# A change to a kernel

A Trainium2 kernel in raw Bass. Each change is traced through the code before it is run; then its result is given, and at the end why.

## The inputs

From the reference program:

~~~python
kernel_name = 'mk_audio_tower_d1_tok_audfeat512_r4_056e57'
~~~

The reference program's inputs, by name, type and shape:

~~~text
x: float32 [64, 64, 7]
L0_tok_W: float32 [128, 4680]
L0_tok_b: float32 [128]
L0_attn_w_qkv: float32 [1536, 128]
L0_attn_u_qkv: float32 [128]
L0_attn_sigma_qkv: float32 []
L0_attn_w_out: float32 [128, 512]
L0_attn_b_out: float32 [128]
L0_attn_u_out: float32 [512]
L0_attn_sigma_out: float32 []
L0_attn_temperature: float32 []
L0_ffn_gate_w: float32 [8, 128]
L0_ffn_w1: float32 [8, 512, 128]
L0_ffn_w2: float32 [8, 128, 512]
L0_ffn_w3: float32 [8, 512, 128]
L0_ffn_sw1: float32 [512, 128]
L0_ffn_sw2: float32 [128, 512]
~~~

## The kernel

This version passes the check below. Parts that the changes do not touch are left out, as marked.

~~~python
from contextlib import ExitStack
import concourse.bass as bass
from concourse import mybir
F32 = mybir.dt.float32
F32R = mybir.dt.float32r
BF16 = mybir.dt.bfloat16
I32 = mybir.dt.int32
U32 = mybir.dt.uint32
ALU = mybir.AluOpType
ACT = mybir.ActivationFunctionType
AX = mybir.AxisListType.X
P = 128
SEQS, LEN, CHANNELS = 64, 64, 8
TILES = SEQS * LEN // P
DIM = 128
HEADS, HEAD_DIM = 8, 64
PAIRS = HEADS // 2
INNER = HEADS * HEAD_DIM
EXPERTS, HIDDEN = 8, 512
HC = HIDDEN // P
SORTED = TILES + EXPERTS - 1
ROW = DIM + 1
C2 = CHANNELS * CHANNELS
C3 = C2 * CHANNELS
LOW = 1 + CHANNELS + C2
UC = C3 // P
EPS = 1e-5
NO_TOKEN = 1 << 20
GROUP = 4
GROUPS = TILES // GROUP
FILL = SORTED // 3
SMALL_STEPS, NORM_STEPS, ROUTE_STEPS = 15, 11, 21
SQUARED_STEP = 7
def spread(ap, axis, shape):
    return ap.unsqueeze(axis).to_broadcast(shape)
def build(nc, x_next, x_prev, w_low, w_high, tok_b, wqkv_t, wqkv, u_qkv, wout_t, wout, u_out, b_out,
          scalars, gate_t, w13_t, w2_t, sw1_t, sw2_t, square, mask_c, steps, out):
    with ExitStack() as ctx:
        def sb(name, shape, dt=F32):
            return ctx.enter_context(nc.sbuf_tensor(name, shape, dt))
        def sem(name):
            return ctx.enter_context(nc.semaphore(name))
# ... lines 43 to 46 left out
        w13 = sb("w13", [P, EXPERTS, 2 * HIDDEN])
# ... lines 48 to 54 stand in the diff
                yield flat[:, at:at + size]
                at += size
        in_c = TILES * CHANNELS
        whigh_in, wqkvT_in, wqkv_sb, wlow_in = parts(
            w13[:].rearrange("p e n -> p (e n)"), UC * CHANNELS * DIM, 3 * INNER, 3 * INNER, CHANNELS * DIM)
# ... lines 60 to 67 stand in the diff
        fill = fill.rearrange("p (t r) -> p t r", r=ROW)
        t3, t4 = (t.rearrange("p (t c) -> p t c", c=CHANNELS) for t in (t3, t4))
        uq = sb("uq", [P, 1])
        woutT = sb("woutT", [P, PAIRS, DIM])
        uo = sb("uo", [P, PAIRS])
        bout = sb("bout", [P, DIM])
# ... lines 74 to 84 stand in the diff
        rev_expert = stepc[:, 0:EXPERTS]
        tile_edges = stepc[:, EXPERTS:EXPERTS + TILES]
        tile_index = stepc[:, EXPERTS + TILES:]
        v = sb("v", [P, TILES, CHANNELS])
        vh = sb("vh", [P, TILES, CHANNELS])
        levels = sb("levels", [P, TILES * (LOW + C2)])
# ... lines 91 to 98 stand in the diff
        utl = sb("utl", [P, UC, P], F32R)
        lowth = sb("lowth", [LOW, P], F32R)
        lowtl = sb("lowtl", [LOW, P], F32R)
        z = sb("z", [P, CHANNELS, DIM])
# ... lines 103 to 122 stand in the diff
        powers = sb("powers", [P, 2])
# ... lines 124 to 131 left out
        fac = sb("fac", [P, 8])
        def taker(*hosts):
            parts = [[t, 0] for t in hosts]
            def take(*shape):
                size = 1
                for n in shape:
                    size *= n
                for part in parts:
                    flat, at = part
                    if at + size <= flat.shape[1]:
                        part[1] = at + size
                        ap = flat[:, at:at + size]
                        names = "abcd"[:len(shape)]
                        if len(shape) == 1:
                            return ap
                        return ap.rearrange(f"p ({' '.join(names)}) -> p {' '.join(names)}",
# ... lines 148 to 161 stand in the diff
        best = sb("best", [P, 2, TILES])
        tot = late(EXPERTS, TILES)
# ... lines 164 to 168 left out
        pos_f = late(TILES)
        pos = sb("pos", [P, TILES], U32)
# ... lines 171 to 183 stand in the diff
        ids = sb("ids", [P, SORTED], U32)
        rowsT = late(2, P)
        act = late_wide(2, HIDDEN)
# ... lines 187 to 196 stand in the diff
        filled, fill_sent = sem("fill_written"), sem("fill_sent")
        consts_cast = sem("consts_cast")
# ... lines 199 to 220 stand in the diff
        rooted = [sem("ln1_rooted"), sem("ln2_rooted")]
        powers_set = sem("powers_set")
# ... lines 223 to 229 stand in the diff
        out_sent = [sem(f"out_sent{n}") for n in range(GROUPS)]
# ... lines 231 to 239 left out
        def _(sp):
# ... lines 241 to 249 left out
            sp.dma_start(wqkvT_in, wqkv_t).then_inc(ld_att, 16)
            sp.dma_start(woutT[:], wout_t).then_inc(ld_att, 16)
            sp.dma_start(bout[:], b_out).then_inc(ld_att, 16)
            sp.dma_start(gateT[:], gate_t).then_inc(ld_att, 16)
            sp.dma_start(wqkv_sb, wqkv).then_inc(ld_sn, 16)
            sp.dma_start(wout_sb, wout).then_inc(ld_sn, 16)
            sp.dma_start(uq[:], u_qkv).then_inc(ld_sn, 16)
# ... lines 257 to 270 stand in the diff
                sp.dma_start(x2T_dram[:, bass.ds(t * P, P)], x2t[:]).then_inc(x2T_sent, 16)
# ... lines 272 to 276 left out
            sp.wait_ge(x2T_sent, 16 * 2 * GROUP)
# ... lines 278 to 295 left out
            with sp.Fori(2, SORTED - 2, 2) as j:
                for k in range(2):
                    sp.wait_ge(rT_psum, j + (k - 1))
                    sp.wait_ge(id_kept, j + (k - 1))
                    sp.dma_start(rows[:, k, :], sorted_rows[bass.ds((j + k) * P, P), :]).then_inc(rows_in[k], 16)
# ... lines 301 to 304 left out
        def _(pool):
# ... lines 306 to 314 stand in the diff
            def level3(s, first=False):
                if not first:
                    pool.wait_ge(u4_psum, s)
                shape = [P, 1, C2, CHANNELS]
# ... lines 319 to 374 stand in the diff
            pool.wait_ge(x2_kept, TILES)
# ... lines 376 to 382 left out
            for j in range(SORTED):
                pool.wait_ge(y_done, j + 1)
                nc.gpsimd.indirect_dma_start(
                    out=out[:, :], out_offset=bass.IndirectOffsetOnAxis(ap=ids[:, j:j + 1], axis=0),
                    in_=y[:, j % 2, :], in_offset=None, bounds_check=TILES * P - 1, oob_is_err=False,
                    compute_op=ALU.add).then_inc(y_sent[j % 2], 16)
# ... lines 389 to 391 left out
        def _(a):
            A = nc.scalar
            for c in range(UC):
                a.wait_ge(ld_sig[c], 16)
# ... lines 396 to 408 stand in the diff
                A.copy(low_tile[:], low[:, bass.ds(s, 1), :].rearrange("p o a -> p (o a)")).then_inc(low_ready, 1)
            def features_hi(s):
                a.wait_ge(u4_psum, s + 1)
                A.copy(uth[:].rearrange("p c t -> p (c t)"), B[0][:]).then_inc(u4_hi, 1)
# ... lines 413 to 419 stand in the diff
                    a.wait_ge(x2T_sent, 16 * t)
                A.copy(x2t[:], B[4][:, 0:P]).then_inc(x2T_sb, 1)
            def keep_x2(t):
# ... lines 423 to 469 stand in the diff
            with a.Fori(2, TILES - 3) as i:
                iteration(i, True, True)
# ... lines 472 to 476 left out
            def x_group_hi(g, k, first=False):
                if not first:
# ... lines 479 to 494 stand in the diff
                    x_group_hi(g + (k + 1), 1 - k)
                    gelus(g + k, k)
# ... lines 497 to 502 left out
            def rows_transposed(j, k):
                a.wait_ge(rT_psum, j + 1)
                nc.scalar.copy(rowsT[:, k, :], B[0][:, 0:P]).then_inc(rT_sb, 1)
# ... lines 506 to 527 left out
        def _(d):
# ... lines 529 to 555 left out
            for n in range(TILES // per):
                s2 = B[2 + n][:].rearrange("p (t c) -> p t c", c=C2)
                ts = slice(n * per, (n + 1) * per)
                for into in (low[:, ts, 1 + CHANNELS:LOW], g3[:, ts, :]):
# ... lines 560 to 567 stand in the diff
                return V.tensor_tensor(out_, x_, hi.bitcast(F32), ALU.subtract).then_inc(done, 1)
            for c in range(UC):
                d.wait_ge(w_hi, c + 1)
# ... lines 571 to 578 stand in the diff
                nonlocal n_norm
# ... lines 580 to 582 left out
            d.wait_ge(norm_mm, 1)
            nstep(V.tensor_copy(wu[:], B[6][:, 0:nq + 1]))
            d.wait_ge(norm_mm, 2)
# ... lines 586 to 608 left out
            def layer_norm(n, done, t, src, dst):
# ... lines 610 to 614 left out
                V.tensor_scalar(rstd[:, n, 0:1], meanvar[:, n, 1:2], EPS, None, ALU.add).then_inc(done, 1)
                d.wait_ge(rooted[n], t + 1)
                return V.tensor_scalar(dst, src, meanvar[:, n, 0:1], rstd[:, n, 1:2], ALU.subtract, ALU.mult)
            def weigh(s, half, first=False):
# ... lines 619 to 625 stand in the diff
            def tile_h(t):
                return one(h[:, bass.ds(t, 1), :])
            def first_norm(t):
                d.wait_ge(h_psum, t + 1)
                V.tensor_tensor(tile_h(t), B[3][:, P:P + DIM], tokb[:], ALU.add).then_inc(h_read, 1)
                d.wait_ge(h_read, t + 1)
                carry()
# ... lines 633 to 646 stand in the diff
                    .then_inc(h2_done, 1)
            def second_norm(t, first=False):
                if not first:
                    d.wait_ge(x2_kept, t)
                    d.wait_ge(x2T_psum, t)
                d.wait_ge(h2_done, t + 1)
                carry()
                layer_norm(1, ln2, t, tile_h(t), x2n[:]).then_inc(x2_ready, 1)
# ... lines 655 to 692 stand in the diff
# ... lines 693 to 695 left out
            x_lo(0)
# ... lines 697 to 714 stand in the diff
                remainder(xgl[k], xg_in[:, k, :], xgh[:, k, :], xg_lo)
# ... lines 716 to 736 left out
            last = incl[:, :, TILES - 1]
# ... lines 738 to 755 left out
            rstep(V.tensor_tensor(upt[:], spread(end_t, 1, se), spread(tile_index, 2, se), ALU.is_le))
# ... lines 757 to 785 stand in the diff
                d.wait_ge(rows_in[k], (j - k) * 8 + 16)
                V.tensor_copy(ids[:, bass.ds(j, 1)], rows[:, k, DIM:ROW].bitcast(U32)).then_inc(id_kept, 1)
            def gate(j, k):
                d.wait_ge(silu_done, j + 1)
                V.tensor_tensor(hid[:, k, :], act[:, k, :], B[2 + 2 * k][:], ALU.mult).then_inc(hid_done, 1)
# ... lines 791 to 808 left out
        def _(pe):
            T = nc.tensor
            def mm(out_, lhsT, rhs, start=True, stop=True):
# ... lines 812 to 817 stand in the diff
            pe.wait_ge(small, 3)
            per = 512 // C2
            for n in range(TILES // per):
                last = mm(B[2 + n][:], before, e2[:, n * per:(n + 1) * per, :].rearrange("p t c -> p (t c)"))
# ... lines 822 to 827 stand in the diff
            for c in range(PAIRS):
                last = mm(B[6][:, nq:nq + 1], woutT[:, c, :], uo[:, c:c + 1], c == 0, c == PAIRS - 1)
            last.then_inc(norm_mm, 1)
# ... lines 831 to 833 left out
            for c in range(PAIRS):
                last = mm(B[7][:, 1 + c:2 + c], wout_sb[:, col(c)], wu[:, nq:nq + 1])
# ... lines 836 to 850 stand in the diff
                    if not first:
                        pe.wait_ge(z_sb, 2 * s - 1)
                    pe.wait_ge(u4_hi, 2 * s + 2)
                    pe.wait_ge(u4_lo, 2 * s + 2)
                for n in range(lo, hi):
                    half_, c = divmod(n, UC + 1)
                    bank, cols = B[1 + half_][:], col(half_, 512)
                    if c < UC:
                        uh, ul, wh_, wl_ = uth[:, c, :], utl[:, c, :], whigh[:, 0, c, cols], whigh[:, 1, c, cols]
                    else:
                        uh, ul, wh_, wl_ = lowth[:], lowtl[:], wlow[:, 0, cols], wlow[:, 1, cols]
                    mm(bank, uh, wh_, c == 0, False)
                    mm(bank, uh, wl_, False, False)
                    last = mm(bank, ul, wh_, False, c == UC)
# ... lines 865 to 878 stand in the diff
                return mm(out_, lhs[1], rhs[0], False, True)
            def x2_columns(t):
                pe.wait_ge(x2_ready, t + 1)
                T.transpose(B[4][:, 0:P], x2n[:], ident).then_inc(x2T_psum, 1)
# ... lines 883 to 977 stand in the diff
            features(2, 1)
# ... lines 979 to 983 left out
            iteration(TILES - 1, False, False, False)
# ... lines 985 to 991 stand in the diff
                    if not first:
                        pe.wait_ge(gelu_done, g * HC + (c + 1 - HC))
# ... lines 994 to 1008 stand in the diff
            mm(B[6][:, 0:TILES * EXPERTS], below, oh[:].rearrange("p t e -> p (t e)"))
            mm(B[7][:, 0:TILES * EXPERTS], ones, oh[:].rearrange("p t e -> p (t e)")).then_inc(rank_psum, 1)
# ... lines 1011 to 1138 left out
~~~

## The check

Each version is built for the chip and then run in the instruction-level simulator with its race detector on. The run must end, and the outputs must be finite and agree with the reference within bounds. A version can fail by a data race, a semaphore race, a deadlock, NaN or inf, wrong values, a read of memory that it has not written, or a refusal by the build. The simulator fills memory that was never written with NaN and refuses most reads of bytes that still belong to an earlier tile.

## Change 1, to the kernel above

~~~diff
--- before.py
+++ after.py
@@ -48,7 +48,8 @@
         whigh = sb("whigh", [P, 2, UC, CHANNELS * DIM], F32R)
         wlow = sb("wlow", [LOW, 2, CHANNELS * DIM], F32R)
         tokb = sb("tokb", [P, DIM])
-        wqkvT = sb("wqkvT", [P, 2, 3 * INNER], F32R)
+        qkw = sb("qkw", [P, HEADS, DIM])
+        vow = sb("vow", [P, 2, HEADS * DIM], F32R)
         def parts(flat, *sizes):
             at = 0
             for size in sizes:
@@ -60,8 +61,8 @@
         whigh_in = whigh_in.rearrange("p (c n) -> p c n", c=UC)
         wqkv_sb = wqkv_sb.rearrange("p (c d) -> p c d", d=DIM)
         wlow_in = wlow_in[0:LOW, :]
-        e2, xn_in, xp_in, wout_sb, sw1_in, sw2_in = parts(
-            h[:].rearrange("p t d -> p (t d)"), TILES * C2, in_c, in_c, INNER, HIDDEN, HIDDEN)
+        e2, xn_in, xp_in, wout_sb, sw1_in = parts(
+            h[:].rearrange("p t d -> p (t d)"), TILES * C2, in_c, in_c, INNER, HIDDEN)
         e2 = e2.rearrange("p (t a) -> p t a", a=C2)
         xn_in, xp_in = (t.rearrange("p (t c) -> p t c", c=CHANNELS) for t in (xn_in, xp_in))
         fill, t3, t4 = parts(x2[:].rearrange("p t r -> p (t r)"), FILL * ROW, in_c, in_c)
@@ -74,11 +75,9 @@
         scal = sb("scal", [P, 3])
         gateT = sb("gateT", [P, EXPERTS])
         sw1 = sb("sw1", [P, 2, HIDDEN], F32R)
-        sw2 = sb("sw2", [P, 2, HC, DIM], F32R)
+        sw2 = sb("sw2", [P, HC, DIM])
         sq = sb("sq", [P, 5, P])
         ident, before, upto, below, ones = (sq[:, n, :] for n in range(5))
-        before_r = sb("before_r", [P, P], F32R)
-        upto_r = sb("upto_r", [P, P], F32R)
         ident_b = sb("ident_b", [P, P], BF16)
         mask = sb("mask", [P, C3], BF16)
         stepc = sb("stepc", [P, EXPERTS + TILES + SORTED])
@@ -91,8 +90,6 @@
         low = levels[:, 0:TILES * LOW].rearrange("p (t a) -> p t a", a=LOW)
         g3 = levels[:, TILES * LOW:].rearrange("p (t a) -> p t a", a=C2)
         e3 = sb("e3", [P, C3])
-        e3h = sb("e3h", [P, C3], F32R)
-        e3l = sb("e3l", [P, C3], F32R)
         g4 = sb("g4", [P, C3])
         low_tile = sb("low_tile", [P, LOW])
         uth = sb("uth", [P, UC, P], F32R)
@@ -103,20 +100,16 @@
         maskf = z[:].rearrange("p c d -> p (c d)")[:, 0:C3]
         z4 = sb("z4", [P, 4, DIM])
         z1 = sb("z1", [P, DIM])
-        z1h = sb("z1h", [P, DIM], F32R)
-        z1l = sb("z1l", [P, DIM], F32R)
         xn = sb("xn", [P, DIM])
+        xT = sb("xT", [P, P])
         xTh = sb("xTh", [P, P], F32R)
         xTl = sb("xTl", [P, P], F32R)
-        qz = sb("qz", [P, PAIRS, 2, 2, LEN])
-        kT = sb("kT", [P, PAIRS, P])
-        vv = sb("vv", [P, HEADS, HEAD_DIM + 1])
+        xqk = sb("xqk", [P, PAIRS, 2, 2, LEN])
+        xvo = sb("xvo", [P, HEADS, DIM])
         rowmax = sb("rowmax", [P, HEADS])
         prob = sb("prob", [P, HEADS, LEN])
-        rinv = sb("rinv", [P, HEADS])
+        rinv = sb("rinv", [P, 2, HEADS])
         pz = sb("pz", [P, PAIRS, 2, 2, LEN])
-        on = sb("on", [P, HEADS, HEAD_DIM])
-        oT = sb("oT", [P, PAIRS, P])
         stats = sb("stats", [P, 2, 6])
         meanvar = sb("meanvar", [P, 2, 2])
         rstd = sb("rstd", [P, 2, 2])
@@ -148,14 +141,12 @@
                                             **dict(zip(names, shape)))
                 raise AssertionError("no room")
             return take
-        def flat4(t):
-            return t[:].rearrange("p a b c d -> p (a b c d)")
         tail = sb("tail", [P, 2 * HIDDEN])[:]
-        late = taker(levels[:, EXPERTS * HC * DIM:], e3[:], g4[:], vv[:].rearrange("p a b -> p (a b)"),
-                     on[:].rearrange("p a b -> p (a b)"), oT[:].rearrange("p a b -> p (a b)"),
-                     kT[:].rearrange("p a b -> p (a b)"), prob[:].rearrange("p a b -> p (a b)"),
-                     z4[:].rearrange("p a b -> p (a b)"))
-        late_wide = taker(z[:].rearrange("p c d -> p (c d)"), flat4(qz), flat4(pz), tail)
+        late = taker(levels[:, EXPERTS * HC * DIM:], e3[:], g4[:], xvo[:].rearrange("p a b -> p (a b)"),
+                     prob[:].rearrange("p a b -> p (a b)"), z4[:].rearrange("p a b -> p (a b)"))
+        wide = (z[:].rearrange("p c d -> p (c d)"), xqk[:].rearrange("p a b c d -> p (a b c d)"),
+                pz[:].rearrange("p a b c d -> p (a b c d)"), tail)
+        late_wide = taker(*wide)
         w2 = levels[:, 0:EXPERTS * HC * DIM].rearrange("p (e c d) -> p e c d", e=EXPERTS, c=HC)
         oh = late(TILES, EXPERTS)
         pick = late(TILES, EXPERTS)
@@ -171,13 +162,10 @@
         upt = late(SORTED, EXPERTS)
         exp_f = late(SORTED)
         exp_i = sb("exp_i", [P, SORTED], I32)
-        wh = whigh[:].rearrange("p s c n -> p (s c n)")
-        half = HC * GROUP * P
-        ghh = [wh[:, (2 * k) * half:(2 * k + 1) * half].rearrange("p (c t) -> p c t", c=HC) for k in range(2)]
-        ghl = [wh[:, (2 * k + 1) * half:(2 * k + 2) * half].rearrange("p (c t) -> p c t", c=HC) for k in range(2)]
-        gelu = late_wide(2, GROUP * P)
+        gelu_take = taker(*wide)
+        gelu = [[gelu_take(GROUP * P) for c in range(HC)] for k in range(2)]
         xg_in = sb("xg_in", [P, 2, GROUP * P])
-        late_r = taker(wqkvT[:].rearrange("p s n -> p (s n)"))
+        late_r = taker(vow[:].rearrange("p s n -> p (s n)"))
         xgh = late_r(2, GROUP * P)
         xgl = [late_r(GROUP * P), uth[:].rearrange("p c t -> p (c t)")]
         rows = late(2, ROW)
@@ -187,10 +175,7 @@
         hid = late_wide(2, HIDDEN)
         hidT = late_wide(2, HC, P)
         y = late(2, DIM)
-        b56 = ctx.enter_context(nc.psum_tensor("bank56", [P, 2, 512], F32))
-        B = {n: ctx.enter_context(nc.psum_tensor(f"bank{n}", [P, 512], F32)) for n in (0, 1, 2, 3, 4, 7)}
-        B[5], B[6] = b56[:, 0, :], b56[:, 1, :]
-        heads_out = b56[:, :, 0:4 * (HEAD_DIM + 1)].rearrange("p b (h e) -> p b h e", h=4)
+        B = [ctx.enter_context(nc.psum_tensor(f"bank{n}", [P, 512], F32)) for n in range(8)]
         ld_x, ld_c, ld_sn, ld_att, ld_ffn, ld_sw = (
             sem(f"loaded_{n}") for n in ("x", "const", "norms", "attention", "experts", "shared"))
         ld_sig = [sem(f"loaded_signature{c}") for c in range(UC + 1)]
@@ -199,22 +184,21 @@
         pads_zeroed = sem("pads_zeroed")
         ids_written = sem("ids_written")
         w_hi, w_lo = sem("signature_weights_hi"), sem("signature_weights_lo")
-        q_hi, q_lo = sem("qkv_weights_hi"), sem("qkv_weights_lo")
+        ww_psum, ww_hi, ww_lo, qkw_sb = (sem("weight_products_psum"), sem("value_out_weights_hi"),
+                                         sem("value_out_weights_lo"), sem("query_key_weights"))
         sw_hi, sw_lo = sem("shared_weights_hi"), sem("shared_weights_lo")
         small, s1_psum, s2_psum = sem("small_levels"), sem("s1_psum"), sem("s2_psum")
         norm_root, norm_mm, norm_step, exp_temp = (sem("norm_root"), sem("norm_matmul"), sem("norm_step"),
                                                    sem("exp_temperature"))
-        e3_ready, e3_hi, e3_lo, low_ready = sem("e3_ready"), sem("e3_hi"), sem("e3_lo"), sem("low_ready")
+        e3_ready, low_ready = sem("e3_ready"), sem("low_ready")
         u4_psum, u4_hi, u4_lo = sem("u4_psum"), sem("u4_hi"), sem("u4_lo")
         y_psum, z_sb, tree, h_psum, h_read = sem("y_psum"), sem("z_sb"), sem("tree"), sem("h_psum"), sem("h_read")
         ln1, ln2, xn_ready, xT_psum = sem("ln1"), sem("ln2"), sem("xn_ready"), sem("xT_psum")
         xT_hi, xT_lo = sem("xT_hi"), sem("xT_lo")
-        q_psum, k_psum, v_psum = sem("q_psum"), sem("k_psum"), sem("v_psum")
-        q_sb, k_sb, v_sb = sem("q_sb"), sem("k_sb"), sem("v_sb")
+        g_psum, g_sb, vo_psum, vo_sb = sem("xqk_psum"), sem("xqk_sb"), sem("xvo_psum"), sem("xvo_sb")
         s_psum, soft, shifted, exp_done = sem("scores_psum"), sem("row_max"), sem("shifted"), sem("exp_done")
+        summed, normalised = sem("row_sums"), sem("probabilities")
         p_psum, pA_sb, pB_sb = sem("probT_psum"), sem("probT_first_seq"), sem("probT_second_seq")
-        o_psum, o_inv, on_ready, oT_psum, o_sb = (sem("o_psum"), sem("o_inverse"), sem("o_normalised"),
-                                                  sem("oT_psum"), sem("o_sb"))
         h_biased, att_psum, h2_done = sem("h_biased"), sem("attention_psum"), sem("h2_done")
         x2_ready, x2T_psum, x2T_sb, x2_kept = sem("x2_ready"), sem("x2T_psum"), sem("x2T_sb"), sem("x2_kept")
         lg_psum, lg_sb = sem("logits_psum"), sem("logits_sb")
@@ -223,7 +207,6 @@
         route, rank_psum, pos_ready, scattered = (sem("route_step"), sem("rank_psum"), sem("pos_ready"),
                                                   sem("scattered"))
         xg_hi, xg_lo, gelu_done = sem("x_group_hi"), sem("x_group_lo"), sem("gelu_done")
-        gh_hi, gh_lo = sem("gelu_hi"), sem("gelu_lo")
         up_psum, down_psum, added = sem("up_psum"), sem("down_psum"), sem("added")
         x2T_sent = sem("x2T_sent")
         xg_loaded = [sem(f"x_group_loaded{n}") for n in range(2)]
@@ -257,14 +240,14 @@
             sp.dma_start(uo[:], u_out).then_inc(ld_sn, 16)
             sp.dma_start(scal[:], scalars).then_inc(ld_sn, 16)
             sp.dma_start(sw1_in, sw1_t).then_inc(ld_sw, 16)
-            sp.dma_start(sw2_in.rearrange("p (c d) -> p c d", c=HC), sw2_t).then_inc(ld_sw, 16)
+            sp.dma_start(sw2[:], sw2_t).then_inc(ld_sw, 16)
             sp.wait_ge(filled, 1)
             for n in range(SORTED // FILL):
                 sp.dma_start(sorted_rows[n * FILL * P:(n + 1) * FILL * P, :].rearrange("(t p) r -> p t r", p=P),
                              fill).then_inc(fill_sent, 16)
             sp.wait_ge(w_lo, UC + 1)
-            sp.wait_ge(q_lo, 1)
             sp.wait_ge(norm_mm, 2)
+            sp.wait_ge(ww_psum, 4)
             sp.dma_start(w13[:], w13_t).then_inc(ld_ffn, 16)
             def spill(t):
                 sp.wait_ge(x2T_sb, t + 1)
@@ -306,9 +289,7 @@
             nc.gpsimd.memset(powers[:, 0:1], -0.5).then_inc(powers_set, 1)
             nc.gpsimd.memset(powers[:, 1:2], 0.5).then_inc(powers_set, 1)
             pool.wait_ge(powers_set, 2)
-            nc.gpsimd.memset(qz[:], 0.0).then_inc(pads_zeroed, 1)
             nc.gpsimd.memset(pz[:], 0.0).then_inc(pads_zeroed, 1)
-            nc.gpsimd.memset(vv[:, :, HEAD_DIM:], 1.0).then_inc(pads_zeroed, 1)
             nc.gpsimd.memset(fill[:, :, 0:DIM], 0.0)
             nc.gpsimd.memset(fill[:, :, DIM:ROW].bitcast(I32), NO_TOKEN).then_inc(filled, 1)
             G = nc.gpsimd
@@ -319,56 +300,41 @@
                 def by3(t):
                     return t[:].rearrange("p (o a c) -> p o a c", o=1, c=CHANNELS)
                 G.tensor_tensor(by3(e3), spread(low[:, bass.ds(s, 1), 1 + CHANNELS:LOW], 3, shape),
-                                spread(v[:, bass.ds(s, 1), :], 2, shape), ALU.mult).then_inc(e3_ready, 1)
+                                spread(v[:, bass.ds(s, 1), :], 2, shape), ALU.mult)
                 G.tensor_tensor(by3(g4), spread(g3[:, bass.ds(s, 1), :], 3, shape),
-                                spread(vh[:, bass.ds(s, 1), :], 2, shape), ALU.mult)
-            def level3_rest(s):
-                pool.wait_ge(e3_hi, s + 1)
-                G.tensor_tensor(e3l[:], e3[:], e3h[:].bitcast(F32), ALU.subtract).then_inc(e3_lo, 1)
+                                spread(vh[:, bass.ds(s, 1), :], 2, shape), ALU.mult).then_inc(e3_ready, 1)
             def add_channels(s):
                 pool.wait_ge(z_sb, 2 * s + 2)
                 G.tensor_tensor(z4[:], z[:, 0:4, :], z[:, 4:8, :], ALU.add).then_inc(tree, 1)
-                pool.wait_ge(tree, 5 * s + 1)
+                pool.wait_ge(tree, 3 * s + 1)
                 G.tensor_tensor(z4[:, 0:2, :], z4[:, 0:2, :], z4[:, 2:4, :], ALU.add).then_inc(tree, 1)
-                pool.wait_ge(tree, 5 * s + 2)
+                pool.wait_ge(tree, 3 * s + 2)
                 G.tensor_tensor(z1[:], z4[:, 0, :], z4[:, 1, :], ALU.add).then_inc(tree, 1)
-                G.tensor_tensor(z1h[:], z4[:, 0, :], z4[:, 1, :], ALU.add).then_inc(tree, 1)
-                pool.wait_ge(tree, 5 * s + 4)
-                G.tensor_tensor(z1l[:], z1[:], z1h[:].bitcast(F32), ALU.subtract).then_inc(tree, 1)
             def root(n, done, t):
                 pool.wait_ge(done, 3 * t + 3)
                 G.tensor_tensor(rstd[:, n, 1:2], rstd[:, n, 0:1], powers[:, 0:1], ALU.pow) \
                     .then_inc(rooted[n], 1)
-            def iteration(i, f, acc, prev=True):
+            def iteration(i, f, acc):
+                if acc:
+                    add_channels(i + 1)
+                    root(0, ln1, i + 1)
                 if f:
                     level3(i + 3)
-                if prev:
-                    root(1, ln2, i - 1)
-                if acc:
-                    add_channels(i + 1)
-                if f:
-                    level3_rest(i + 3)
-                if acc:
-                    root(0, ln1, i + 1)
+                root(1, ln2, i)
             pool.wait_ge(small, SMALL_STEPS)
             level3(0, True)
             pool.wait_ge(norm_step, SQUARED_STEP)
             G.tensor_tensor(fac[:, 2:4], fac[:, 2:4], powers[:, 1:2].to_broadcast([P, 2]), ALU.pow) \
                 .then_inc(norm_root, 1)
-            level3_rest(0)
             level3(1)
-            level3_rest(1)
             add_channels(0)
             root(0, ln1, 0)
             level3(2)
-            level3_rest(2)
-            iteration(0, True, True, False)
-            with pool.Fori(1, TILES - 3) as i:
+            with pool.Fori(0, TILES - 3) as i:
                 iteration(i, True, True)
             iteration(TILES - 3, False, True)
             iteration(TILES - 2, False, True)
             iteration(TILES - 1, False, False)
-            root(1, ln2, TILES - 1)
             nc.gpsimd.iota(x2[:, :, DIM:ROW].bitcast(I32), pattern=[[P, TILES], [1, 1]], base=0,
                            channel_multiplier=1).then_inc(ids_written, 1)
             pool.wait_ge(pos_ready, 1)
@@ -396,13 +362,11 @@
                 A.copy(whigh[:, 0, c, :], whigh_in[:, c, :]).then_inc(w_hi, 1)
             a.wait_ge(ld_sig[UC], 16)
             A.copy(wlow[:, 0, :], wlow_in).then_inc(w_hi, 1)
-            a.wait_ge(ld_att, 64)
-            A.copy(wqkvT[:, 0, :], wqkvT_in).then_inc(q_hi, 1)
+            a.wait_ge(ww_psum, 4)
+            for n in range(2):
+                A.copy(vow[:, 0, n * 512:(n + 1) * 512], B[5 - 5 * n][:]).then_inc(ww_hi, 1)
             a.wait_ge(ld_sn, 80)
             A.activation(fac[:, 0:1], scal[:, 2:3], ACT.Exp).then_inc(exp_temp, 1)
-            def level3_hi(s):
-                a.wait_ge(e3_ready, s + 1)
-                A.copy(e3h[:], e3[:]).then_inc(e3_hi, 1)
             def low_features(s, first=False):
                 if not first:
                     a.wait_ge(u4_psum, s)
@@ -413,7 +377,8 @@
                 A.copy(lowth[:], B[3][0:LOW, 0:P]).then_inc(u4_hi, 1)
             def x_hi(t):
                 a.wait_ge(xT_psum, t + 1)
-                A.copy(xTh[:], B[4][:, 0:P]).then_inc(xT_hi, 1)
+                A.copy(xTh[:], B[3][:, 2 * P:3 * P]).then_inc(xT_hi, 1)
+                A.copy(xT[:], B[3][:, 2 * P:3 * P]).then_inc(xT_hi, 1)
             def x2_transposed(t, first=False):
                 a.wait_ge(x2T_psum, t + 1)
                 if not first:
@@ -423,47 +388,40 @@
                 a.wait_ge(x2_ready, t + 1)
                 A.copy(x2[:, bass.ds(t, 1), 0:DIM].rearrange("p o d -> p (o d)"), x2n[:]).then_inc(x2_kept, 1)
             def iteration(i, f, acc, prev=True, second=False):
-                a.wait_ge(q_psum, i + 1)
-                for half_ in range(2):
-                    part = slice(half_ * HEAD_DIM, (half_ + 1) * HEAD_DIM)
-                    A.activation(qz[part, :, :, half_, :],
-                                 B[5][part, :].rearrange("p (c s q) -> p c s q", c=PAIRS, s=2),
-                                 ACT.Copy, scale=fac[part, 1:2]).then_inc(q_sb, 1)
-                a.wait_ge(v_psum, i + 1)
-                A.copy(vv[:, :, 0:HEAD_DIM], B[7][:].rearrange("p (h e) -> p h e", h=HEADS)).then_inc(v_sb, 1)
+                for n in range(2):
+                    a.wait_ge(g_psum, 2 * i + (n + 1))
+                    A.activation(xqk[:, 2 * n:2 * n + 2].rearrange("p c s h q -> p (c s h q)"), B[5 + n][:],
+                                 ACT.Copy, scale=fac[:, 1:2]).then_inc(g_sb, 1)
+                for n in range(2):
+                    a.wait_ge(vo_psum, 2 * i + (n + 1))
+                    A.copy(xvo[:, 4 * n:4 * n + 4, :].rearrange("p h d -> p (h d)"), B[7 - 2 * n][:]) \
+                        .then_inc(vo_sb, 1)
                 if f:
-                    level3_hi(i + 3)
                     low_features(i + 3)
+                if prev:
+                    keep_x2(i - 1)
                 a.wait_ge(shifted, i + 1)
                 A.activation(prob[:], prob[:], ACT.Exp).then_inc(exp_done, 1)
-                if prev:
-                    keep_x2(i - 1)
+                if acc:
+                    x_hi(i + 1)
                 a.wait_ge(p_psum, i + 1)
                 A.copy(pz[0:LEN, :, :, 0, :],
-                       B[5][0:LEN, :].rearrange("k (c h q) -> k c h q", c=PAIRS, h=2)).then_inc(pA_sb, 1)
+                       B[6][0:LEN, :].rearrange("k (c h q) -> k c h q", c=PAIRS, h=2)).then_inc(pA_sb, 1)
                 if prev:
                     x2_transposed(i - 1, second)
-                a.wait_ge(oT_psum, i + 1)
-                A.copy(oT[:].rearrange("p c t -> p (c t)"), B[7][:]).then_inc(o_sb, 1)
-                if acc:
-                    x_hi(i + 1)
                 if f:
                     features_hi(i + 3)
-            level3_hi(0)
             low_features(0, True)
-            level3_hi(1)
             features_hi(0)
             low_features(1)
             a.wait_ge(norm_step, NORM_STEPS)
-            a.wait_ge(pads_zeroed, 3)
+            a.wait_ge(pads_zeroed, 1)
             x_hi(0)
             features_hi(1)
-            level3_hi(2)
             low_features(2)
             features_hi(2)
             a.wait_ge(ld_sw, 32)
             A.copy(sw1[:, 0, :], sw1_in).then_inc(sw_hi, 1)
-            A.copy(sw2[:, 0, :, :].rearrange("p c d -> p (c d)"), sw2_in).then_inc(sw_hi, 1)
             a.wait_ge(fill_sent, 16 * (SORTED // FILL))
             iteration(0, True, True, False)
             iteration(1, True, True, True, True)
@@ -479,16 +437,16 @@
                     a.wait_ge(up_psum, (g - 1) * HC)
                 a.wait_ge(xg_loaded[k], (g - k) * 8 + 16)
                 A.copy(xgh[:, k, :], xg_in[:, k, :]).then_inc(xg_hi, 1)
-            def gelus(g, k):
+            def gelus(g, k, first=False):
+                if not first:
+                    a.wait_ge(down_psum, g - 1)
                 for c in range(HC):
                     a.wait_ge(up_psum, g * HC + (c + 1))
-                    if not (isinstance(g, int) and g == 0 and c < 2):
-                        a.wait_ge(gh_lo, g * HC + (c - 1))
-                    A.activation(gelu[:, c % 2, :], B[c][:], ACT.Gelu).then_inc(gelu_done, 1)
+                    A.activation(gelu[k][c], B[c][:], ACT.Gelu).then_inc(gelu_done, 1)
             x_group_hi(0, 0, True)
             x_group_hi(1, 1, True)
-            gelus(0, 0)
-            gelus(1, 1)
+            gelus(0, 0, True)
+            gelus(1, 1, True)
             x_group_hi(2, 0)
             with a.Fori(2, GROUPS - 2, 2) as g:
                 for k in range(2):
@@ -560,8 +518,6 @@
                     step(V.tensor_tensor(into, into, s2, ALU.add))
             assert n_small == SMALL_STEPS
             d.wait_ge(ld_c, 64)
-            V.tensor_copy(before_r[:], before).then_inc(consts_cast, 1)
-            V.tensor_copy(upto_r[:], upto).then_inc(consts_cast, 1)
             V.tensor_copy(ident_b[:], ident).then_inc(consts_cast, 1)
             V.tensor_copy(mask[:], maskf).then_inc(consts_cast, 1)
             def remainder(out_, x_, hi, done):
@@ -571,8 +527,14 @@
                 remainder(whigh[:, 1, c, :], whigh_in[:, c, :], whigh[:, 0, c, :], w_lo)
             d.wait_ge(w_hi, UC + 1)
             remainder(wlow[:, 1, :], wlow_in, wlow[:, 0, :], w_lo)
-            d.wait_ge(q_hi, 1)
-            remainder(wqkvT[:, 1, :], wqkvT_in, wqkvT[:, 0, :], q_lo)
+            d.wait_ge(ww_psum, 4)
+            for n in range(2):
+                V.tensor_copy(qkw[:, 4 * n:4 * n + 4, :].rearrange("p h d -> p (h d)"), B[3 + n][:]) \
+                    .then_inc(qkw_sb, 1)
+            for n in range(2):
+                d.wait_ge(ww_hi, n + 1)
+                cols = slice(n * 512, (n + 1) * 512)
+                remainder(vow[:, 1, cols], B[5 - 5 * n][:], vow[:, 0, cols], ww_lo)
             nq = 3 * INNER // P
             n_norm = 0
             def nstep(ins):
@@ -619,7 +581,7 @@
                 cs = slice(half * 4, half * 4 + 4)
                 d.wait_ge(y_psum, 2 * s + (half + 1))
                 if half == 0 and not first:
-                    d.wait_ge(tree, 5 * s - 4)
+                    d.wait_ge(tree, 3 * s - 2)
                 V.tensor_tensor(z[:, cs, :], B[1 + half][:].rearrange("p (c d) -> p c d", c=4),
                                 spread(v[:, bass.ds(s, 1), cs].rearrange("p o c -> p (o c)"), 2, [P, 4, DIM]),
                                 ALU.mult).then_inc(z_sb, 1)
@@ -633,14 +595,14 @@
                 layer_norm(0, ln1, t, tile_h(t), xn[:]).then_inc(xn_ready, 1)
                 V.tensor_tensor(tile_h(t), tile_h(t), bout[:], ALU.add).then_inc(h_biased, 1)
             def x_lo(t):
-                d.wait_ge(xT_hi, t + 1)
-                remainder(xTl[:], B[4][:, 0:P], xTh[:], xT_lo)
+                d.wait_ge(xT_hi, 2 * t + 2)
+                remainder(xTl[:], B[3][:, 2 * P:3 * P], xTh[:], xT_lo)
             def features_lo(s):
                 d.wait_ge(u4_hi, 2 * s + 2)
                 remainder(utl[:].rearrange("p c t -> p (c t)"), B[0][:], uth[:].rearrange("p c t -> p (c t)"),
                           u4_lo)
                 remainder(lowtl[:], B[3][0:LOW, 0:P], lowth[:], u4_lo)
-            def residual(t, first=False):
+            def residual(t):
                 d.wait_ge(att_psum, t + 1)
                 d.wait_ge(h_biased, t + 1)
                 V.scalar_tensor_tensor(tile_h(t), B[7][:, 0:DIM], fac[:, 6:7], tile_h(t), ALU.mult, ALU.add) \
@@ -655,38 +617,34 @@
             def keep_logits(t):
                 d.wait_ge(lg_psum, t + 1)
                 V.tensor_copy(one(logits[:, bass.ds(t, 1), :]), B[4][:, P:P + EXPERTS]).then_inc(lg_sb, 1)
-            def iteration(i, f, u, acc, prev=True, second=True):
+            def iteration(i, f, u, acc, prev=True):
                 if acc:
                     weigh(i + 1, 1)
-                if prev:
-                    residual(i - 1)
-                d.wait_ge(k_psum, i + 1)
-                V.tensor_copy(kT[:].rearrange("p c t -> p (c t)"), B[6][:]).then_inc(k_sb, 1)
-                if prev:
-                    second_norm(i - 1, second)
+                    first_norm(i + 1)
                 d.wait_ge(s_psum, i + 1)
                 sc = B[4][:].rearrange("p (c k) -> p c k", k=LEN)
                 V.tensor_reduce(rowmax[:], sc, AX, ALU.max).then_inc(soft, 1)
                 d.wait_ge(soft, i + 1)
                 V.tensor_tensor(prob[:], sc, spread(rowmax[:], 2, [P, HEADS, LEN]), ALU.subtract) \
                     .then_inc(shifted, 1)
-                if acc:
-                    first_norm(i + 1)
                 if u:
                     weigh(i + 2, 0)
+                d.wait_ge(exp_done, i + 1)
+                V.reduce_sum(rinv[:, 0, :], prob[:], axis=AX).then_inc(summed, 1)
+                d.wait_ge(summed, 2 * i + 1)
+                V.reciprocal(rinv[:, 1, :], rinv[:, 0, :]).then_inc(summed, 1)
+                d.wait_ge(summed, 2 * i + 2)
+                V.tensor_tensor(prob[:], prob[:], spread(rinv[:, 1, :], 2, [P, HEADS, LEN]), ALU.mult) \
+                    .then_inc(normalised, 1)
+                if acc:
+                    x_lo(i + 1)
                 d.wait_ge(p_psum, i + 1)
                 V.tensor_copy(pz[LEN:P, :, :, 1, :],
-                              B[5][LEN:P, :].rearrange("k (c h q) -> k c h q", c=PAIRS, h=2)).then_inc(pB_sb, 1)
-                d.wait_ge(o_psum, i + 1)
-                inv = rinv[:].rearrange("p (b h) -> p b h", b=2)
-                V.reciprocal(inv.unsqueeze(3), heads_out[:, :, :, HEAD_DIM:]).then_inc(o_inv, 1)
-                d.wait_ge(o_inv, i + 1)
-                V.tensor_tensor(on[:].rearrange("p (b h) e -> p b h e", b=2), heads_out[:, :, :, 0:HEAD_DIM],
-                                spread(inv, 3, [P, 2, 4, HEAD_DIM]), ALU.mult).then_inc(on_ready, 1)
+                              B[6][LEN:P, :].rearrange("k (c h q) -> k c h q", c=PAIRS, h=2)).then_inc(pB_sb, 1)
                 if prev:
                     keep_logits(i - 1)
-                if acc:
-                    x_lo(i + 1)
+                residual(i)
+                second_norm(i, not prev)
                 if f:
                     features_lo(i + 3)
             features_lo(0)
@@ -697,18 +655,14 @@
             features_lo(1)
             weigh(1, 0)
             features_lo(2)
-            d.wait_ge(sw_hi, 2)
+            d.wait_ge(sw_hi, 1)
             remainder(sw1[:, 1, :], sw1_in, sw1[:, 0, :], sw_lo)
-            remainder(sw2[:, 1, :, :].rearrange("p c d -> p (c d)"), sw2_in, sw2[:, 0, :, :].rearrange("p c d -> p (c d)"), sw_lo)
             iteration(0, True, True, True, False)
-            iteration(1, True, True, True, True, True)
-            with d.Fori(2, TILES - 3) as i:
-                iteration(i, True, True, True, True, False)
-            iteration(TILES - 3, False, True, True, True, False)
-            iteration(TILES - 2, False, False, True, True, False)
-            iteration(TILES - 1, False, False, False, True, False)
-            residual(TILES - 1)
-            second_norm(TILES - 1)
+            with d.Fori(1, TILES - 3) as i:
+                iteration(i, True, True, True)
+            iteration(TILES - 3, False, True, True)
+            iteration(TILES - 2, False, False, True)
+            iteration(TILES - 1, False, False, False)
             keep_logits(TILES - 1)
             def x_group_lo(g, k):
                 d.wait_ge(xg_hi, g + 1)
@@ -757,29 +711,18 @@
             rstep(V.reduce_sum(exp_f[:], upt[:], axis=AX))
             V.tensor_scalar(exp_i[:], exp_f[:], float(EXPERTS - 1), None, ALU.min).then_inc(pos_ready, 1)
             assert n_route == ROUTE_STEPS
-            def split_gelu(g, k):
-                for c in range(HC):
-                    d.wait_ge(gelu_done, g * HC + (c + 1))
-                    V.tensor_copy(ghh[k][:, c, :], gelu[:, c % 2, :]).then_inc(gh_hi, 1)
-                    d.wait_ge(gh_hi, g * HC + (c + 1))
-                    remainder(ghl[k][:, c, :], gelu[:, c % 2, :], ghh[k][:, c, :], gh_lo)
             def add_shared(g, k):
                 d.wait_ge(down_psum, g + 1)
                 hg = h[:, bass.ds(g * GROUP, GROUP), :].rearrange("p t d -> p (t d)")
                 V.tensor_tensor(hg, hg, B[4 + k][:], ALU.add).then_inc(added, 1)
-            split_gelu(0, 0)
-            split_gelu(1, 1)
             x_group_lo(2, 0)
             add_shared(0, 0)
             with d.Fori(2, GROUPS - 2, 2) as g:
                 for k in range(2):
                     x_group_lo(g + (k + 1), 1 - k)
-                    split_gelu(g + k, k)
                     add_shared(g + (k - 1), 1 - k)
             x_group_lo(GROUPS - 1, 1)
-            split_gelu(GROUPS - 2, 0)
             add_shared(GROUPS - 3, 1)
-            split_gelu(GROUPS - 1, 1)
             add_shared(GROUPS - 2, 0)
             add_shared(GROUPS - 1, 1)
             def keep_ids(j, k):
@@ -812,6 +755,8 @@
                 return T.matmul(out_, lhsT, rhs, start=start, stop=stop)
             def col(c, n=P):
                 return slice(c * n, (c + 1) * n)
+            def place(hd):
+                return hd % 2 * PAIRS + hd // 2
             pe.wait_ge(ld_c, 64)
             pe.wait_ge(small, 1)
             mm(B[1][:, 0:TILES * CHANNELS], before, v[:].rearrange("p t c -> p (t c)")).then_inc(s1_psum, 1)
@@ -822,6 +767,17 @@
             last.then_inc(s2_psum, 1)
             pe.wait_ge(ld_sn, 80)
             pe.wait_ge(ld_att, 64)
+            pe.wait_ge(small, SMALL_STEPS)
+            for n in range(2):
+                rows_ = slice(n * HEAD_DIM, (n + 1) * HEAD_DIM)
+                for c in range(PAIRS):
+                    last = mm(B[3 + n][:, col(c)], wqkv_sb[rows_, c, :], wqkv_sb[rows_, PAIRS + c, :])
+                last.then_inc(ww_psum, 1)
+            for n in range(2):
+                rows_ = slice(n * HEAD_DIM, (n + 1) * HEAD_DIM)
+                for c in range(PAIRS):
+                    last = mm(B[5 - 5 * n][:, col(c)], wqkv_sb[rows_, 2 * PAIRS + c, :], woutT[rows_, c, :])
+                last.then_inc(ww_psum, 1)
             nq = 3 * INNER // P
             for c in range(nq):
                 mm(B[6][:, c:c + 1], wqkvT_in[:, col(c)], uq[:])
@@ -836,15 +792,16 @@
             last.then_inc(norm_mm, 1)
             pe.wait_ge(norm_step, 4)
             mm(B[6][:, 32:36], ones, nrm[:]).then_inc(norm_mm, 1)
-            def features(s, part):
+            def features(s, part, read=True):
                 if part == 0:
-                    pe.wait_ge(e3_lo, s + 1)
+                    pe.wait_ge(e3_ready, s + 1)
                 for c in range(2 * part, 2 * part + 2):
                     T.matmul(B[0][:, col(c)], g4[:, col(c)], ident, is_transpose=True, start=True, stop=False)
-                    mm(B[0][:, col(c)], e3h[:, col(c)], before_r[:], False, False)
-                    mm(B[0][:, col(c)], e3l[:, col(c)], before_r[:], False, True)
+                    mm(B[0][:, col(c)], e3[:, col(c)], before, False, True)
                 if part == 1:
                     pe.wait_ge(low_ready, s + 1)
+                    if read:
+                        pe.wait_ge(xT_lo, s - 1)
                     T.transpose(B[3][0:LOW, 0:P], low_tile[:], ident).then_inc(u4_psum, 1)
             def project(s, lo, hi, first=False):
                 if lo == 0:
@@ -865,14 +822,11 @@
                     if c == UC:
                         last.then_inc(y_psum, 1)
             def accumulate(s):
-                pe.wait_ge(tree, 5 * s + 5)
-                mm(B[3][:, P:P + DIM], upto_r[:], z1h[:], True, False)
-                mm(B[3][:, P:P + DIM], upto_r[:], z1l[:], False, True).then_inc(h_psum, 1)
-            def x_columns(t, first=False):
+                pe.wait_ge(tree, 3 * s + 3)
+                mm(B[3][:, P:P + DIM], upto, z1[:]).then_inc(h_psum, 1)
+            def x_columns(t):
                 pe.wait_ge(xn_ready, t + 1)
-                if not first:
-                    pe.wait_ge(lg_sb, t - 1)
-                T.transpose(B[4][:, 0:P], xn[:], ident).then_inc(xT_psum, 1)
+                T.transpose(B[3][:, 2 * P:3 * P], xn[:], ident).then_inc(xT_psum, 1)
             def three(out_, lhs, rhs):
                 mm(out_, lhs[0], rhs[0], True, False)
                 mm(out_, lhs[0], rhs[1], False, False)
@@ -883,95 +837,81 @@
             def router(t):
                 pe.wait_ge(x2T_sb, t + 1)
                 mm(B[4][:, P:P + EXPERTS], x2t[:], gateT[:]).then_inc(lg_psum, 1)
-            def iteration(i, f, u, acc, prev=True, second=False):
+            def iteration(i, f, u, acc, prev=True):
                 x = (xTh[:], xTl[:])
-                pe.wait_ge(xT_hi, i + 1)
+                pe.wait_ge(xT_hi, 2 * i + 2)
+                if prev:
+                    pe.wait_ge(vo_sb, 2 * i)
+                for hd in range(HEADS):
+                    by_pair = B[5 + hd // 4][:].rearrange("p (c s h q) -> p c h s q", c=2, s=2, h=2)
+                    last = mm(by_pair[:, hd // 2 % 2, hd % 2, :, :], qkw[:, place(hd), :], xT[:])
+                    if hd % 4 == 3:
+                        last.then_inc(g_psum, 1)
                 pe.wait_ge(xT_lo, i + 1)
-                for c in range(PAIRS):
-                    last = three(B[5][:, col(c)], [wqkvT[:, n, col(c)] for n in range(2)], x)
-                last.then_inc(q_psum, 1)
-                for c in range(PAIRS):
-                    last = three(B[6][:, col(c)], [wqkvT[:, n, col(PAIRS + c)] for n in range(2)], x)
-                last.then_inc(k_psum, 1)
                 if prev:
                     pe.wait_ge(h2_done, i)
-                three(B[7][:], x, [wqkvT[:, n, 2 * INNER:] for n in range(2)]).then_inc(v_psum, 1)
+                three(B[7][:], x, [vow[:, n, 0:512] for n in range(2)]).then_inc(vo_psum, 1)
                 if u:
                     project(i + 2, 0, 2)
-                pe.wait_ge(q_sb, 2 * i + 2)
-                pe.wait_ge(k_sb, i + 1)
+                pe.wait_ge(g_sb, 2 * i + 1)
+                three(B[5][:], x, [vow[:, n, 512:] for n in range(2)]).then_inc(vo_psum, 1)
+                if acc:
+                    accumulate(i + 1)
+                pe.wait_ge(g_sb, 2 * i + 2)
+                if prev:
+                    pe.wait_ge(lg_sb, i - 1)
                 T.matmul(B[4][:], ident_b[:], mask[:], start=True, stop=False)
                 for c in range(PAIRS):
                     for s in range(2):
-                        last = mm(B[4][:, col(2 * c + s, LEN)], qz[:, c, s, :, :].rearrange("p h q -> p (h q)"),
-                                  kT[:, c, col(s, LEN)], False, c == PAIRS - 1 and s == 1)
+                        last = mm(B[4][:, col(2 * c + s, LEN)],
+                                  xqk[:, c, s, :, :].rearrange("p h q -> p (h q)"),
+                                  xT[:, col(s, LEN)], False, c == PAIRS - 1 and s == 1)
                 last.then_inc(s_psum, 1)
                 if u:
-                    project(i + 2, 2, 4)
-                if acc:
-                    accumulate(i + 1)
-                if u:
+                    project(i + 2, 2, 5)
                     if acc:
                         pe.wait_ge(z_sb, 2 * i + 4)
-                    project(i + 2, 4, 6)
-                pe.wait_ge(exp_done, i + 1)
+                    project(i + 2, 5, 7)
+                pe.wait_ge(normalised, i + 1)
                 for c in range(PAIRS):
-                    last = T.transpose(B[5][:, col(c)], prob[:, 2 * c:2 * c + 2, :].rearrange("p s k -> p (s k)"),
+                    last = T.transpose(B[6][:, col(c)], prob[:, 2 * c:2 * c + 2, :].rearrange("p s k -> p (s k)"),
                                        ident)
                 last.then_inc(p_psum, 1)
+                if acc:
+                    x_columns(i + 1)
                 if prev:
                     x2_columns(i - 1)
                 if u:
-                    project(i + 2, 6, 7)
-                pe.wait_ge(v_sb, i + 1)
+                    project(i + 2, 7, 8)
+                pe.wait_ge(vo_sb, 2 * i + 2)
                 pe.wait_ge(pA_sb, i + 1)
                 pe.wait_ge(pB_sb, i + 1)
-                for c in range(PAIRS):
-                    for hd in range(2):
-                        n = 2 * c + hd
-                        last = mm(heads_out[:, n // 4, n % 4, :], pz[:, c, hd, :, :].rearrange("k s q -> k (s q)"), vv[:, n, :])
-                last.then_inc(o_psum, 1)
+                for hd in range(HEADS):
+                    last = mm(B[7][:, 0:DIM], pz[:, hd // 2, hd % 2, :, :].rearrange("k s q -> k (s q)"),
+                              xvo[:, place(hd), :], hd == 0, hd == HEADS - 1)
+                last.then_inc(att_psum, 1)
                 if prev:
                     router(i - 1)
                 if u:
-                    project(i + 2, 7, 8)
+                    project(i + 2, 8, 10)
                 if f:
                     features(i + 3, 0)
-                pe.wait_ge(on_ready, i + 1)
-                for c in range(PAIRS):
-                    last = T.transpose(B[7][:, col(c)], on[:, 2 * c:2 * c + 2, :].rearrange("p s k -> p (s k)"),
-                                       ident)
-                last.then_inc(oT_psum, 1)
-                if u:
-                    project(i + 2, 8, 9)
-                pe.wait_ge(o_sb, i + 1)
-                for c in range(PAIRS):
-                    last = mm(B[7][:, 0:DIM], oT[:, c, :], woutT[:, c, :], c == 0, c == PAIRS - 1)
-                last.then_inc(att_psum, 1)
-                if u:
-                    project(i + 2, 9, 10)
-                if acc:
-                    if prev:
-                        x_columns(i + 1)
-                    else:
-                        x_columns(i + 1, True)
-                if f:
-                    pe.wait_ge(h_read, i + 2)
                     features(i + 3, 1)
-            pe.wait_ge(small, SMALL_STEPS)
-            pe.wait_ge(norm_mm, 3)
+            pe.wait_ge(consts_cast, 2)
             pe.wait_ge(norm_step, 5)
-            pe.wait_ge(consts_cast, 4)
+            pe.wait_ge(ww_lo, 2)
+            pe.wait_ge(qkw_sb, 2)
             features(0, 0)
-            features(0, 1)
+            features(0, 1, False)
             pe.wait_ge(w_lo, UC + 1)
-            pe.wait_ge(q_lo, 1)
             project(0, 0, 10, True)
             accumulate(0)
             pe.wait_ge(h_read, 1)
             features(1, 0)
-            features(1, 1)
-            x_columns(0, True)
+            features(1, 1, False)
+            pe.wait_ge(u4_hi, 4)
+            pe.wait_ge(u4_lo, 4)
+            x_columns(0)
             pe.wait_ge(z_sb, 2)
             project(1, 0, 10)
             features(2, 0)
@@ -985,7 +925,7 @@
             pe.wait_ge(lg_sb, TILES - 1)
             x2_columns(TILES - 1)
             router(TILES - 1)
-            pe.wait_ge(sw_lo, 2)
+            pe.wait_ge(sw_lo, 1)
             def up(g, k, first=False):
                 pe.wait_ge(xg_lo, g + 1)
                 for c in range(HC):
@@ -994,15 +934,13 @@
                     three(B[c][:], [sw1[:, n, col(c)] for n in range(2)], (xgh[:, k, :], xgl[k])) \
                         .then_inc(up_psum, 1)
             def down(g, k, first=False):
-                pe.wait_ge(gh_lo, (g + 1) * HC)
+                pe.wait_ge(gelu_done, (g + 1) * HC)
                 if not first:
                     pe.wait_ge(added, g - 1)
                 for t in range(GROUP):
                     for c in range(HC):
-                        out_, gh_h, gh_l = B[4 + k][:, col(t)], ghh[k][:, c, col(t)], ghl[k][:, c, col(t)]
-                        mm(out_, gh_h, sw2[:, 0, c, :], c == 0, False)
-                        mm(out_, gh_h, sw2[:, 1, c, :], False, False)
-                        last = mm(out_, gh_l, sw2[:, 0, c, :], False, c == HC - 1)
+                        last = mm(B[4 + k][:, col(t)], gelu[k][c][:, col(t)], sw2[:, c, :],
+                                  c == 0, c == HC - 1)
                 last.then_inc(down_psum, 1)
             up(0, 0, True)
             pe.wait_ge(route, 5)
~~~

### Trace

1. Hunks in order.
- `wqkvT` becomes `qkw` (fp32) and `vow` (F32R); `sw2` turns plain fp32 and is loaded directly; `before_r`, `upto_r`, `e3h/e3l`, `z1h/z1l` go.
- `qz,kT,vv,on,oT` are replaced by `xT`, `xqk`, `xvo`; `rinv` gets two rows.
- The `late`, `wide` and `late_r` hosts change; `gelu` becomes eight 512-element buffers over z, xqk, pz and tail.
- PSUM becomes eight plain banks.
- Semaphores: `ww_*`, `qkw_sb`, `g_*`, `vo_*`, `summed` and `normalised` are added; `q_*`, `k_*`, `v_*`, `o_*`, `e3_hi/lo` and `gh_*` are removed.
- SP: the w13 load waits `ww_psum` 4.
- Pool: three tree steps per tile, and a new order in `iteration`.
- Scalar: vow, xT, xqk and xvo copies; `x_hi` reads B[3].
- Vector: softmax is normalised before the transpose; `residual(i)` moves into iteration i; `split_gelu` goes.
- PE: weight products, a new iteration, and a new prologue with `pe.wait_ge(u4_hi, 4)` and `pe.wait_ge(u4_lo, 4)` before `x_columns(0)`.

2. Weight products. Parity n uses 64 partitions at 64n and writes B3, B4 (qkw), then B5, B0 (vow). Different row tiles use different banks, which the Trainium skill's PSUM page requires for concurrent row tiles. Four 128-column products fill each 512-column bank. Head hd sits at parity*4 + pair, which is `place(hd)`. The `s2` sums in B2..B5 were consumed before `pe.wait_ge(small, SMALL_STEPS)`. `ww_psum` reaches exactly 4. B0 and B3 are rewritten by `features(0, ...)` only after `ww_lo` 2 and `qkw_sb` 2. Closed.

3. Does the w13 load overwrite `wqkv_sb` too soon? PE reads it in the products (`ww_psum` 4) and in the norm matmuls (`norm_mm` 2), and SP waits for both. Closed.

4. Space in the aliases. `gelu` needs 8*512 = 4096 and `wide` has 4*1024. `late_r` needs 1024 + 512 out of 2048. For `late`, hosts are 288, 512, 512, 1024, 512 and 512; some of its allocations are in lines 164 to 168, which are left out, so the total cannot be formed.

5. Shared experts. `gelus(g, k)` rewrites `gelu[k]` after `down_psum` ≥ g-1, that is, after `down(g-2)`. At g=2 the value is 1, given by `down(0)`. `down` waits `gelu_done` (g+1)*4. `sw_hi` and `sw_lo` now count one each, matching their waits; `sw2` is covered because Scalar waits `ld_sw` 32 first. Closed.

6. Iteration, banks B5, B6, B7, at i=2. B5 is rewritten after `vo_sb` 4, meaning both xvo copies of tile 1. B5's second use waits `g_sb` 5. B6 takes probT after `g_sb` 6; its readers split at partition 64, so they use different quadrants. B7 waits `h2_done` 2, and attention waits `vo_sb` 6. The products for xqk land as c, s, h, q through `by_pair`, the layout the scores read. B4 waits `lg_sb` 1, which is `keep_logits(0)`, the last logits written there. Closed.

7. Iteration, bank B3, shared by low features, h and xT. `accumulate(i+1)` follows `xT_lo` i+1 and the u4 waits of `project(i+2, 0, 2)`. `x_columns(i+1)` follows `xn_ready`, hence Vector's read of h. `features(i+3, 1)` waits `xT_lo` i+2. That Vector count follows `xT_hi` 2t+2, so Scalar's two reads are over as well. Steady state closes.

8. Does the steady state deadlock on that `xT_lo`? PE issues `x_columns(i+1)` earlier in the same iteration. Scalar's `x_hi(i+1)` precedes its wait for `p_psum`, and Vector's `x_lo(i+1)` follows `normalised`. Neither needs `features(i+3, 1)`. No cycle here.

9. Prologue: is the new pair of waits on PE satisfiable? PE order is:
`features(0, 0)`, `features(0, 1, False)`, `pe.wait_ge(w_lo, UC + 1)`, `project(0, 0, 10, True)`, `accumulate(0)`, `pe.wait_ge(h_read, 1)`, `features(1, 0)`, `features(1, 1, False)`, `pe.wait_ge(u4_hi, 4)`, `pe.wait_ge(u4_lo, 4)`, `x_columns(0)`.
The purpose is plain: xT moved into B3, where `features(1, 1)` has just put its low transpose, so its readers must finish first.

10. Who brings `u4_hi` to 4? `features_hi(s)` increments it twice, once for `uth` and once for `lowth`. `features_hi(0)` gives 2 and `features_hi(1)` gives 4. Scalar's printed order is:
`low_features(0, True)`, `features_hi(0)`, `low_features(1)`, `a.wait_ge(norm_step, NORM_STEPS)`, `a.wait_ge(pads_zeroed, 1)`, `x_hi(0)`, `features_hi(1)`.
So `x_hi(0)` stands before `features_hi(1)`, and it opens with `a.wait_ge(xT_psum, t + 1)`, at t=0 a wait for 1.

11. Who brings `xT_psum` to 1? The printed increment is on the transpose in `x_columns`, and the first call is `x_columns(0)`, behind PE's wait for `u4_hi` 4. PE waits for Scalar's `features_hi(1)`; Scalar is held in `x_hi(0)`, waiting for PE's `x_columns(0)`. Both streams are in program order, so `u4_hi` stays at 2 and `xT_psum` at 0.

12. Could another instruction break the cycle? The prologue hunk is continuous and holds a single `x_columns(0)`. Scalar's prologue is likewise printed without a gap between `features_hi(0)` and `features_hi(2)`. Vector repeats the same cycle: `x_lo(0)` stands before `features_lo(1)`. It waits `xT_hi` 2, while PE wants `u4_lo` 4, and only 2 exist after `features_lo(0)`. In the old code `x_columns(0, True)` followed `features(1, 1)` with no u4 wait and wrote B4, so this order was harmless there.

13. Is PE stopped before that point by anything else? `accumulate(0)` needs `tree` 3, from Pool's `add_channels(0)`. Pool reaches it after `level3(1)`, which needs `u4_psum` 1, given by `features(0, 1, False)`. `features(1, 0)` needs `e3_ready` 2 and `low_ready` 2 comes from `low_features(1)`, before Scalar's block. PE therefore arrives at the wait and stays. The earlier writes show no race.

14. Remaining places. The Pool multiply into `e3` lost its own increment; the next Pool multiply into `g4` carries it. Per the Trainium skill's GPSIMD page each core finishes its share before starting the next instruction, and an instruction completes when all eight cores have, so `e3_ready` covers both. The reuse of `z1` is ordered because `accumulate(s-1)` precedes `project(s, ..., 10)` on PE.

15. Weighing. The certain fault is the prologue cycle of steps 9 to 12: PE at `u4_hi` 4, Scalar at `xT_psum` 1, and Vector at `xT_hi` 2 behind it. It depends on no timing and comes before any output. The unseen `late` total is the only possible earlier stop, and nothing printed shows it failing. The forecast is that the run hangs in the prologue.

Verdict before the run: it deadlocks (chance of passing: 2 in 100).

### Result

The version deadlocked.

~~~text
DeadlockException: Deadlock detected!
simulate(): machine quiescent with 17 timeline(s) still parked — deadlock:
  core 0 I-1053: parked on SemWait { wait: SyncWait { sync_type: semaphore, id: 145, ant_name: Some("xT_hi"), wait_mode: sem_ge_imm, wait_value: Some(2), wait_reg: None }, receive_overhead_ns: 7 }
  core 0 I-1662: parked on SemWait { wait: SyncWait { sync_type: semaphore, id: 134, ant_name: Some("u4_hi"), wait_mode: sem_ge_imm, wait_value: Some(4), wait_reg: None }, receive_overhead_ns: 12 }
  core 0 I-220: parked on SemWait { wait: SyncWait { sync_type: semaphore, id: 137, ant_name: Some("z_sb"), wait_mode: sem_ge_reg, wait_value: None, wait_reg: Some("Pool_tmp_217") }, receive_overhead_ns: 35 }
  core 0 I-2933: parked on SemWait { wait: SyncWait { sync_type: semaphore, id: 165, ant_name: Some("x2T_sb"), wait_mode: sem_ge_reg, wait_value: None, wait_reg: Some("SP_tmp_87") }, receive_overhead_ns: 0 }
  core 0 I-586: parked on SemWait { wait: SyncWait { sync_type: semaphore, id: 144, ant_name: Some("xT_psum"), wait_mode: sem_ge_imm, wait_value: Some(1), wait_reg: None }, receive_overhead_ns: 8 }
[cut]
~~~

## Why change 1 failed

Another version passed the same check. Against the failing version:

~~~diff
--- before.py
+++ after.py
@@ -906,12 +906,10 @@
             pe.wait_ge(w_lo, UC + 1)
             project(0, 0, 10, True)
             accumulate(0)
-            pe.wait_ge(h_read, 1)
+            x_columns(0)
             features(1, 0)
+            pe.wait_ge(xT_lo, 1)
             features(1, 1, False)
-            pe.wait_ge(u4_hi, 4)
-            pe.wait_ge(u4_lo, 4)
-            x_columns(0)
             pe.wait_ge(z_sb, 2)
             project(1, 0, 10)
             features(2, 0)
~~~

The rule, fixed by the code: each engine runs its printed stream in order, so a wait whose missing increments all stand behind another stream's wait never ends when that other wait needs an instruction that stands behind the first.

On PE, `pe.wait_ge(u4_hi, 4)` precedes `x_columns(0)`, the first increment of `xT_psum`. On Scalar, `x_hi(0)`, with `a.wait_ge(xT_psum, t + 1)`, precedes `features_hi(1)`. `features_hi(0)` has raised `u4_hi` to 2; the other 2 come from `features_hi(1)`. PE needs 4, Scalar needs 1 and holds 0. Vector's `x_lo(0)` needs `xT_hi` 2, and behind it stands `features_lo(1)`, which PE's `u4_lo` 4 would need too.

The message shows these three waits: `u4_hi` 4, `xT_psum` 1, `xT_hi` 2. The Pool wait on `z_sb` and the SP wait on `x2T_sb` are consequences.

The repair cures it. `x_columns(0)` now precedes `features(1, 0)`, both u4 waits are gone, and `pe.wait_ge(xT_lo, 1)` keeps the low transpose off B3 until xT is read. Dropping `h_read` 1 is covered: `first_norm` waits for it before `xn_ready`. In the kernel before the change, `x_columns(0, True)` wrote B4 and had no u4 wait.

A chip would hang too (not run): the Trainium skill's page on debugging hangs lists an unsatisfiable set of semaphore waits as a cause.

The trace in hindsight. Steps 9 to 12 decided it: `u4_hi` 2 of 4 on PE, `xT_psum` 0 of 1 on Scalar, `xT_hi` 0 of 2 on Vector, and the message prints those three waits. Step 3 rests partly on left-out lines: the printed norm matmuls up to `norm_mm` 2 read `wqkvT_in`, `woutT` and `wout_sb`, and none of them reads `wqkv_sb`. Step 13 passes over `h_read` 1, whose Vector call is not printed; the message, with `u4_hi` 4 parked, shows PE got past it. Step 4 left the `late` total open; the program reached simulation, so the build found room. The passing run leaves steps 6 to 8 without a fault that the simulator reports.

To carry over. When a tile moves into a shared PSUM bank and a wait is added before its write, list in order what each reading engine does before the awaited increment, the prologue included. If one of those earlier waits needs the write being guarded, the streams deadlock.
